# Rework of the hand-over from the attention phase to the expert phase: last unit's counting, ranking and totals, order of the last root and gate work, and an early Silu table load

A Trainium2 kernel in raw Bass, reviewed for correctness before it was run.

## The reference

~~~python
import numpy as np
import jax
import jax.numpy as jnp
def _softmax(x, axis=-1):
    return jax.nn.softmax(x, axis=axis)
def _gelu(x):
    return jax.nn.gelu(x, approximate=True)
def _silu(x):
    return jax.nn.silu(x)
def _sigmoid(x):
    return jax.nn.sigmoid(x)
def _layernorm(x, axis=-1, eps=1e-05):
    m = jnp.mean(x, axis=axis, keepdims=True)
    v = jnp.var(x, axis=axis, keepdims=True)
    return (x - m) / jnp.sqrt(v + eps)
def _scatter_add(tgt, idx, src, axis=0):
    return tgt.at[idx].add(src)
def _segment_sum(src, seg, n):
    return jax.ops.segment_sum(src, seg, n)
kernel_name = 'mk_flamingo_gated_d1_seqx_r8_1ed11f'
def setup_inputs(seed: int=0):
    np.random.seed(seed)
    _w = jnp.asarray
    def _rec_inputs():
        import jax
        import jax.numpy as jnp
        _rk = jax.random.key(seed)
        x = 7.22e-05 + 1 * jax.random.normal(jax.random.fold_in(_rk, 1), (32, 128, 128), jnp.float32)
        _lenS = 128 - jax.random.randint(jax.random.fold_in(_rk, 7), (32,), 0, max(1, 128 // 4) + 1, jnp.int32)
        _lenS2 = 128 - jax.random.randint(jax.random.fold_in(_rk, 8), (32,), 0, max(1, 128 // 4) + 1, jnp.int32)
        _ctx_1024P = jax.random.normal(jax.random.fold_in(_rk, 11), (32, 16, 128), jnp.float32)
        _ctx_1024c = jax.random.dirichlet(jax.random.fold_in(_rk, 511), 0.3 * jnp.ones((16,), jnp.float32), (32, 128))
        _ctx_1024t = jnp.einsum('bsk,bkd->bsd', _ctx_1024c, _ctx_1024P)
        _ctx_1024t = _ctx_1024t * jax.lax.rsqrt(jnp.mean(jnp.square(_ctx_1024t)) + 1e-12) * 0.953939
        ctx_1024 = 4.13588e-05 + 0.999923 * (_ctx_1024t + 0.3 * jax.random.normal(jax.random.fold_in(_rk, 611), (32, 128, 128), jnp.float32))
        _g = jax.random.normal(jax.random.fold_in(_rk, 9001), (2, 1), jnp.float32)
        _g = jnp.sign(_g) * jnp.maximum(jnp.abs(_g), 1.0) + (_g == 0) * 1.0
        g_xattn = _g[0]
        g_ffn = _g[1]
        return (x, ctx_1024, g_xattn, g_ffn)
    x, ctx_1024, g_xattn, g_ffn = _rec_inputs()
    def _L0_xattn_setup():
        import jax, jax.numpy as jnp
        import numpy as np
        import math
        B, Q, K = (4, 256, 256)
        D_QUERY = D_KEY = 128
        N_HEAD, D_HIDDEN, D_OUT = (16, 64, 128)
        def _xavier(key, shape):
            fan_out, fan_in = shape
            a = math.sqrt(6.0 / (fan_in + fan_out))
            return jax.random.uniform(key, shape, jnp.float32, -a, a)
        key = jax.random.key(seed)
        ks = jax.random.split(key, 6)
        query = jax.random.normal(ks[0], (B, Q, D_QUERY), jnp.float32)
        key_t = jax.random.normal(ks[1], (B, K, D_KEY), jnp.float32)
        value = jax.random.normal(ks[2], (B, K, D_KEY), jnp.float32)
        Wq = _xavier(ks[3], (N_HEAD * D_HIDDEN, D_QUERY))
        Wk = _xavier(ks[4], (N_HEAD * D_HIDDEN, D_KEY))
        Wv = _xavier(ks[5], (N_HEAD * D_HIDDEN, D_KEY))
        ko = jax.random.split(ks[5], 2)
        Wo = 0.02 * jax.random.normal(ko[0], (D_OUT, N_HEAD * D_HIDDEN), jnp.float32)
        bo = 0.02 * jax.random.normal(ko[1], (D_OUT,), jnp.float32)
        return {'query': query, 'key': key_t, 'value': value, 'Wq': Wq, 'Wk': Wk, 'Wv': Wv, 'Wo': Wo, 'bo': bo}
    _L0_xattn_all = _L0_xattn_setup()
    _L0_xattn_in = {k: v for k, v in _L0_xattn_all.items() if k in ('Wq', 'Wk', 'Wv', 'Wo', 'bo')}
    del _L0_xattn_all
    def _L0_ffn_setup():
        import jax, jax.numpy as jnp
        import numpy as np
        TOP_K = 2
        key = jax.random.key(seed)
        k0, k1, k2, k3, k4 = jax.random.split(key, 5)
        B, S, D, H, E = (4, 256, 128, 256, 8)
        x = jax.random.normal(k0, (B, S, D), dtype=jnp.float32)
        router_w = jax.random.normal(k1, (E, D), dtype=jnp.float32) * D ** (-0.5)
        w_gate = jax.random.normal(k2, (E, D, H), dtype=jnp.float32) * D ** (-0.5)
        w_up = jax.random.normal(k3, (E, D, H), dtype=jnp.float32) * D ** (-0.5)
        w_down = jax.random.normal(k4, (E, H, D), dtype=jnp.float32) * H ** (-0.5)
        return {'x': x, 'router_w': router_w, 'w_gate': w_gate, 'w_up': w_up, 'w_down': w_down}
    _L0_ffn_all = _L0_ffn_setup()
    _L0_ffn_in = {k: v for k, v in _L0_ffn_all.items() if k in ('router_w', 'w_gate', 'w_up', 'w_down')}
    del _L0_ffn_all
    return {'x': x, 'ctx_1024': ctx_1024, 'g_xattn': g_xattn, 'g_ffn': g_ffn, 'L0_xattn_Wq': _L0_xattn_in['Wq'], 'L0_xattn_Wk': _L0_xattn_in['Wk'], 'L0_xattn_Wv': _L0_xattn_in['Wv'], 'L0_xattn_Wo': _L0_xattn_in['Wo'], 'L0_xattn_bo': _L0_xattn_in['bo'], 'L0_ffn_router_w': _L0_ffn_in['router_w'], 'L0_ffn_w_gate': _L0_ffn_in['w_gate'], 'L0_ffn_w_up': _L0_ffn_in['w_up'], 'L0_ffn_w_down': _L0_ffn_in['w_down']}
def reference(x, ctx_1024, g_xattn, g_ffn, L0_xattn_Wq, L0_xattn_Wk, L0_xattn_Wv, L0_xattn_Wo, L0_xattn_bo, L0_ffn_router_w, L0_ffn_w_gate, L0_ffn_w_up, L0_ffn_w_down):
    import jax
    import jax.numpy as jnp
    def _L0_xattn_ref(query, key, value, Wq, Wk, Wv, Wo, bo):
        import jax, jax.numpy as jnp
        import numpy as np
        import math
        B, Q, K = (4, 256, 256)
        D_QUERY = D_KEY = 128
        N_HEAD, D_HIDDEN, D_OUT = (16, 64, 128)
        def _xavier(key, shape):
            fan_out, fan_in = shape
            a = math.sqrt(6.0 / (fan_in + fan_out))
            return jax.random.uniform(key, shape, jnp.float32, -a, a)
        scaling = 1.0 / math.sqrt(D_HIDDEN)
        b, q = query.shape[:2]
        k = key.shape[1]
        qh = (query @ Wq.T).reshape(b, q, N_HEAD, D_HIDDEN) * scaling
        kh = (key @ Wk.T).reshape(b, k, N_HEAD, D_HIDDEN)
        vh = (value @ Wv.T).reshape(b, k, N_HEAD, D_HIDDEN)
        attn = jnp.einsum('bqhd,bkhd->bhqk', qh, kh)
        attn = jax.nn.softmax(attn, axis=-1)
        out = jnp.einsum('bhqk,bkhd->bqhd', attn, vh).reshape(b, q, N_HEAD * D_HIDDEN)
        return out @ Wo.T + bo
    def _L0_ffn_ref(x, router_w, w_gate, w_up, w_down):
        import jax, jax.numpy as jnp
        import numpy as np
        TOP_K = 2
        B, S, D = x.shape
        E = router_w.shape[0]
        xt = x.reshape(-1, D)
        logits = xt @ router_w.T
        topk_vals, topk_idx = jax.lax.top_k(logits, TOP_K)
        g = jax.nn.sigmoid(topk_vals)
        g = g / (g.sum(axis=-1, keepdims=True) + 1e-10)
        out = jnp.zeros_like(xt)
        for e in range(E):
            ge = jnp.sum(jnp.where(topk_idx == e, g, jnp.zeros_like(g)), axis=-1)
            h = jax.nn.silu(xt @ w_gate[e]) * (xt @ w_up[e])
            out = out + ge[:, None] * (h @ w_down[e])
        return out.reshape(B, S, D)
    x = x + jnp.tanh(g_xattn[0]) * _L0_xattn_ref(_layernorm(x, axis=-1), ctx_1024, ctx_1024, L0_xattn_Wq, L0_xattn_Wk, L0_xattn_Wv, L0_xattn_Wo, L0_xattn_bo)
    x = x + jnp.tanh(g_ffn[0]) * _L0_ffn_ref(_layernorm(x, axis=-1), L0_ffn_router_w, L0_ffn_w_gate, L0_ffn_w_up, L0_ffn_w_down)
    return x
_drawn_inputs = setup_inputs
def setup_inputs(seed=0):
    import zlib
    import numpy as np
    out = dict(_drawn_inputs(seed))
    spreads = {}
    factors = {}
    for name, (base, spread) in spreads.items():
        noise = np.random.default_rng([zlib.crc32(name.encode()), seed]).standard_normal(out[name].shape)
        drawn = base * np.exp(spread * noise) if base else spread * noise
        out[name] = jnp.asarray(drawn.astype(out[name].dtype))
    for name, factor in factors.items():
        out[name] = (out[name] * factor).astype(out[name].dtype)
    return out
~~~

## The kernel before

This version passed the check below.

Parts that the change does not touch are left out, as marked.

~~~python
from contextlib import ExitStack
import concourse.bass as bass
from concourse import mybir
F32 = mybir.dt.float32
F32R = mybir.dt.float32r
U32 = mybir.dt.uint32
I32 = mybir.dt.int32
ALU = mybir.AluOpType
ACT = mybir.ActivationFunctionType
AX = mybir.AxisListType
P = 128
B = 32
H, HD = 16, 64
NCH = H * HD // P
E, F = 8, 256
FC = F // P
EPS = 1e-5
ROOT_STEPS = 5
SCALE = 1.0 / HD ** 0.5
UB = 2
BU = 2
BB = UB * BU
OB = 2
STEPS = BB * OB
NBODY = B // BB
NOCT = B * OB
NUNIT = B // UB
K = 2
TOKENS = B * P
REGION = TOKENS + P
NOF = TOKENS // P
NT = TOKENS * K // P + E
RING = 8
BEHIND = 2
NTB = NT // RING
DEST, GATE, ROW = P, P + 1, P + 2
NOWHERE = K * TOKENS
assert NT % RING == 0
GT = 4
NG = B // GT
SPARE = E
PLAN_STEPS = 12
CONSTS = 17
def fills_at(j, first, last):
    q, bb, even = j % (UB * OB), j // OB, j % OB == 0
    slots = {"A": [], "B": [], "C": []}
# ... lines 47 to 68 left out
    return slots
def fills_of(first, last):
    return [(j, s, n) for j in range(STEPS) for s, parts in fills_at(j, first, last).items() for n, _ in enumerate(parts)]
PROLOGUE = [(name, part) for name, parts in
            [("WQ", 2), ("WK", 2), ("XT", 1), ("QK", 8), ("WO", 2), ("VO", 4), ("RW", 1), ("V", 1)] for part in range(parts)]
AHEAD = len(PROLOGUE)
N_FIRST = len(fills_of(True, False))
N_MID = len(fills_of(False, False))
N_LAST = len(fills_of(False, True))
assert N_MID % 2 == 0
BASE = AHEAD + N_FIRST - N_MID
TAIL = BASE + N_MID * (NBODY - 1) + N_LAST
# ... lines 81 to 87 left out
class Body:
    def __init__(self, it, first=False, last=False, second=False):
        self.it, self.first, self.last, self.second = it, first, last, second
        self.plan = fills_of(first, last)
    def slot(self, j, s):
        return [(name, part, bb, self.fill(self.plan.index((j, s, n))))
                for n, (name, part, bb) in enumerate(fills_at(j, self.first, self.last)[s])]
    def fill(self, at):
        return Fill(AHEAD + at) if self.first else Fill(BASE + at, self.it)
    def find(self, name, part, steps):
# ... lines 98 to 121 left out
def build(nc, x, ctxt, g_xattn, g_ffn, Wq, Wk, Wv, Wo, bo, router_w, w_gate, w_up, w_down, out, sorted_rows, results):
    with ExitStack() as ctx:
        def sb(name, shape, dt=F32):
            return ctx.enter_context(nc.sbuf_tensor(name, shape, dt))
        def ps(name):
            return ctx.enter_context(nc.psum_tensor(name, [P, 512], F32))
        def sem(name):
            return ctx.enter_context(nc.semaphore(name))
# ... lines 130 to 234 left out
        pj_moved = [sem(f"pj_moved{i}") for i in range(2)]
        w_hi_ready = sem("w_hi_ready")
        xcT_hi_ready = sem("xcT_hi_ready")
        scored = [sem(f"scored{c}") for c in "ab"]
        max_ready = [sem(f"max_ready{c}") for c in "ab"]
        exp_ready = [sem(f"exp_ready{c}") for c in "ab"]
        probs_ready = [sem(f"probs_ready{c}") for c in "ab"]
        transposed = [sem(f"transposed{c}") for c in "ab"]
        probsT_ready = [sem(f"probsT_ready{c}") for c in "ab"]
        pv_done = [sem(f"pv_done{c}") for c in "ab"]
        rden_ready = [sem(f"rden_ready{c}") for c in "ab"]
        x1_ready, stats2, agg2, rstd2, x2_ready = (sem(s) for s in ("x1_ready", "stats2", "agg2", "rstd2", "x2_ready"))
        top_ready, topi_ready, topf_ready, chosen_ready = (
            sem(n) for n in ("top_ready", "topi_ready", "topf_ready", "chosen_ready"))
        count_chain, counted_ready = sem("count_chain"), sem("counted_ready")
        slots_ready = sem("slots_ready")
        gate_exp, gate_chain, gates_done = sem("gate_exp"), sem("gate_chain"), sem("gates_done")
        dest_ready = sem("dest_ready")
        scattered = [sem(f"scattered{i}") for i in range(BU)]
        spare_written = sem("spare_written")
        pads_written = sem("pads_written")
        plan = sem("plan")
        xt_loaded = [sem(f"xt_loaded{i}") for i in range(RING)]
        xt_turned, xt_hi_ready, xt_ready = sem("xt_turned"), sem("xt_hi_ready"), sem("xt_ready")
        gu_done, silu_ready, hid_ready = sem("gu_done"), sem("silu_ready"), sem("hid_ready")
        hid_turned, hidT_ready, down_done = sem("hid_turned"), sem("hidT_ready"), sem("down_done")
        y_ready = sem("y_ready")
        y_scattered = [sem(f"y_scattered{i}") for i in range(RING)]
        y12_loaded = [sem(f"y12_loaded{i}") for i in range(NG)]
        part_ready, total_ready = sem("part_ready"), sem("total_ready")
        out_stored = sem("out_stored")
        passed = sem("passed")
        block = ctx.enter_context(nc.Block())
        def load_values(table, engine, most):
            return nc.values_load_multi_w_load_instructions(
                table, engines=[engine], min_val=0, max_val=most,
                skip_runtime_bounds_check_because="the tables' entries are clamped where they are made")[1]
        def projected(name, part, us):
            if name == "QK":
                return qkT[:, us % 2, part % 2, part // 2 * 2:part // 2 * 2 + 2, :].rearrange("p c t -> p (c t)")
            return v[:, part // 4, part % 4 * 4:part % 4 * 4 + 4, :].rearrange("p h d -> p (h d)")
        def wait_moved(eng, fills):
            for bank in range(2):
# ... lines 278 to 283 left out
        FIRST, SECOND, LAST = Body(0, first=True), Body(1, second=True), Body(NBODY - 1, last=True)
        @block.sync
        def _(sp):
# ... lines 287 to 317 left out
            for us in range(BU):
                sp.wait_ge(scattered[us], 16 * UB * K * NUNIT // BU)
            sp.wait_ge(pads_written, 16 * E)
            sp.wait_ge(spare_written, 16)
            def load_tiles(it, first=False):
                starts = load_values(first_row[0:1, bass.ds(it * RING, RING)], mybir.EngineType.SP,
                                     E * REGION + (SPARE - 1) * P)
# ... lines 325 to 344 left out
        def _(pool):
# ... lines 346 to 349 left out
            nc.gpsimd.memset(minus_half[:, :], -0.5).then_inc(consts_ready, 1)
            def inverse_root(k, n, counted, agg, chain, done, var, ve, rs, nt):
                at = [0]
                def step(op, last=False):
                    if last:
                        return op.then_inc(done, 1)
                    op.then_inc(chain, 1)
                    at[0] += 1
                    wait_apart(pool, chain, ROOT_STEPS * k + at[0])
                wait_apart(pool, agg, counted)
                step(nc.gpsimd.tensor_scalar(ve, var, EPS, None, ALU.add))
                step(nc.gpsimd.tensor_tensor(rs, ve, minus_half[:, 0:n], ALU.pow))
# ... lines 362 to 365 left out
            def root_x(u):
                inverse_root(u, UB, UB * (u + 1), agg1, root1, rstd1, mv1[:, :, 1], ve1[:, :], rs1[:, :], nt1[:, :])
            def root_x2(b):
                inverse_root(b, 1, b + 1, agg2, root2, rstd2, mv2[:, 1:2], ve2[:, :], rs2[:, :], nt2[:, :])
            pool.wait_ge(consts_ready, 2)
            root_x(0)
            nc.gpsimd.memset(ones[:, :], 1.0).then_inc(consts_ready, 1)
            nc.gpsimd.memset(before[:, :], 1.0).then_inc(consts_ready, 1)
            nc.gpsimd.memset(upto[:, :, :], 1.0).then_inc(consts_ready, 1)
            nc.gpsimd.memset(pad_rows[:, :, :], 0.0).then_inc(consts_ready, 1)
            nc.gpsimd.memset(expert_of[:, 0:BEHIND], 0).then_inc(consts_ready, 1)
            def iota(t, pattern, channel=0):
                nc.gpsimd.iota(t, pattern, base=0, channel_multiplier=channel,
                               allow_small_or_imprecise_dtypes=True).then_inc(consts_ready, 1)
            iota(iota_e[:, :], [[1, E]])
            iota(dest[:, :, :], [[P, B], [TOKENS, K]], 1)
# ... lines 382 to 393 left out
            def residual(u, par, arrived):
                pool.wait_ge(x_loaded[par], arrived)
                nc.gpsimd.tensor_tensor(x1_all[:, bass.ds(u * (UB * P), UB * P)].rearrange("p (b d) -> p b d", b=UB),
                                        x_in[par][:, :, :], bo_t[:, :].unsqueeze(1).to_broadcast([P, UB, P]),
                                        ALU.add).then_inc(xb_ready, 1)
            def count_unit(u, us):
                pool.wait_ge(chosen_ready, u + 1)
                if not (isinstance(u, int) and u == 0):
                    pool.wait_ge(slots_ready, u)
                nc.gpsimd.tensor_tensor(count[:, :, :], chosen[:, us, :, 0, :], chosen[:, us, :, 1, :], ALU.add)\
                  .then_inc(count_chain, 1)
                nc.gpsimd.tensor_copy(counted[:, 0, :], counted[:, UB, :]).then_inc(count_chain, 1)
                for b in range(UB):
                    pool.wait_ge(count_chain, (UB + 1) * u + (2 + b))
                    nc.gpsimd.tensor_tensor(counted[:, b + 1, :], counted[:, b, :], count[:, b, :], ALU.add)\
                      .then_inc(count_chain if b < UB - 1 else counted_ready, 1)
            def scatter_unit(u, us, earlier):
# ... lines 411 to 416 left out
                pool.wait_ge(x2_ready, UB * (u + 1))
                wait_apart(pool, slots_ready, u + 1)
                for b in range(UB):
                    for k in range(K):
# ... lines 421 to 432 left out
                nc.gpsimd.tensor_tensor(wgu_lo[:, e, :], gu_stage[e], wgu_hi[:, e, :].bitcast(F32),
                                        ALU.subtract).then_inc(gu_split, 1)
            def body(bd):
                for j in range(STEPS):
                    if j % OB == 0 and not (bd.first and j == 0):
                        root_x2(bd.batch(j // OB - 1))
                    if j % 4 == 2 and not (bd.first and j < 4):
                        count_unit(bd.unit(j // 4 - 1), (j // 4 + 1) % BU)
                    if j % 4 == 2 and not bd.last:
                        residual(bd.unit(j // 4 + 2), j // 4, 16 * bd.it + 32)
                    if j % 4 == 0 and not bd.last:
                        root_x(bd.unit(j // 4 + 2))
                    if j % 4 == 3:
                        us = j // 4
                        ru = bd.unit(us - 1)
                        if not (bd.first and us == 0):
                            scatter_unit(ru, (us + 1) % BU, None if bd.first or (bd.second and us == 0) else
                                         16 * UB * K * (bd.it + (us - 1)))
            body(FIRST)
            body(SECOND)
            with pool.Fori(2, NBODY - 1) as it:
                body(Body(it))
            body(LAST)
            root_x2(B - 1)
            count_unit(NUNIT - 1, BU - 1)
            scatter_unit(NUNIT - 1, BU - 1, 16 * UB * K * (NBODY - 1))
            def scatter_results(it):
                for r in range(RING):
                    wait_apart(pool, y_ready, RING * it + (r + 1))
                    nc.gpsimd.indirect_dma_start(results, bass.IndirectOffsetOnAxis(xt[:, r, DEST:DEST + 1].bitcast(U32), axis=0),
                                                 y[:, r, :], None)\
                      .then_inc(y_scattered[r], 16)
            with pool.Fori(0, NTB) as it:
                scatter_results(it)
        @block.scalar
        def _(act):
            act.dma_start(gates[:, 0:1], g_xattn.partition_broadcast(P)).then_inc(small_loaded, 16)
            act.dma_start(gates[:, 1:2], g_ffn.partition_broadcast(P)).then_inc(small_loaded, 16)
            act.dma_start(bo_b[:, :], bo.partition_broadcast(P)).then_inc(small_loaded, 16)
            act.dma_start(rw_in[:, :], router_w).then_inc(small_loaded, 16)
            for w in range(2):
                for half in range(2):
                    f = prologue_fill("WQ" if w == 0 else "WK", half)
                    act.wait_ge(pj_full, f.full)
                    nc.scalar.copy(w_hi[w][:, half * 512:half * 512 + 512], pj[f.bank][:, :]).then_inc(w_hi_ready, 1)
            act.wait_ge(small_loaded, 64)
            nc.scalar.activation(tgates[:, :], gates[:, :], ACT.Tanh).then_inc(gates_ready, 1)
            def high_values(part):
                f = prologue_fill("VO", part)
                act.wait_ge(pj_full, f.full)
                nc.scalar.copy(wvo_hi[:, part * 512:part * 512 + 512], pj[f.bank][:, :]).then_inc(w_hi_ready, 1)
            def move(name, part, f, us, when=None):
                if name not in ("XT", "QK", "V", "X2T") or name in ("QK", "V") and on_vector(when, part):
                    return
                act.wait_ge(pj_full, f.full)
                if name == "XT":
                    nc.scalar.copy(xcT_hi[:, :], pj[f.bank][:, :]).then_inc(xcT_hi_ready, 1)
# ... lines 490 to 494 left out
                elif name == "X2T":
                    nc.scalar.copy(x2T[:, :], pj[f.bank][:, 0:P]).then_inc(pj_moved[f.bank], 1)
            def exp_quad(n, c, par, early=False):
                if not early:
                    act.wait_ge(transposed[c], n - 1)
                    act.wait_ge(probs_ready[c], n)
                act.wait_ge(max_ready[c], n + 1)
                for i in range(4):
                    op = nc.scalar.activation(p_buf[:, c, par, i * P:(i + 1) * P], s_ps[c][:, i * P:(i + 1) * P], ACT.Exp,
                                              bias=neg_max[c][:, i:i + 1], scale=1.0, accum_out=sums[c][:, i:i + 1])
                op.then_inc(exp_ready[c], 1)
            def move_transposed(n, c, par, early=False):
                act.wait_ge(transposed[c], n + 1)
                if not early:
                    act.wait_ge(pv_done[c], n - 1)
                nc.scalar.copy(pT_buf[:, c, par, :], t_ps[c][:, :]).then_inc(probsT_ready[c], 1)
            def gate_exps(u, us):
                act.wait_ge(chosen_ready, u + 1)
                nc.scalar.activation(g_exp[:, us, :, :], topv[:, us, :, 0:K], ACT.Exp, scale=-1.0).then_inc(gate_exp, 1)
            move("XT", 0, prologue_fill("XT", 0), 0)
# ... lines 515 to 521 left out
            def body(bd):
                for j in range(STEPS):
# ... lines 524 to 530 left out
                        exp_quad(n + 1, 0, (j + 1) % 2, early=bd.first and j == 0)
                    for c in range(2):
                        move_transposed(n, c, j % 2, early=bd.first and j < 2)
                    run("B")
                    if more:
                        exp_quad(n + 1, 1, (j + 1) % 2, early=bd.first and j == 0)
                    run("C")
                    if j % 4 == 2 and not (bd.first and j < 4):
                        gate_exps(bd.unit(j // 4 - 1), (j // 4 + 1) % BU)
            body(FIRST)
            with act.Fori(1, NBODY - 1) as it:
                body(Body(it))
            body(LAST)
            move("X2T", 0, Fill(TAIL), None)
            gate_exps(NUNIT - 1, BU - 1)
            def high(t, r):
                act.wait_ge(xt_turned, t + 1)
                if not (isinstance(t, int) and t < 2):
                    act.wait_ge(gu_done, t - 1)
                nc.scalar.copy(xtT_hi[:, r % 2, :], xt_ps[r % 2][:, 0:P]).then_inc(xt_hi_ready, 1)
            def gate(t, r):
                act.wait_ge(gu_done, t + 1)
                if not (isinstance(t, int) and t < 2):
                    act.wait_ge(hid_ready, t - 1)
                nc.scalar.activation(silu[:, r % 2, :], gu_ps[r % 2][:, 0:F], ACT.Silu).then_inc(silu_ready, 1)
            def move_hidden(t, r):
                act.wait_ge(hid_turned, t + 1)
                if not (isinstance(t, int) and t < 2):
                    act.wait_ge(down_done, t - 1)
                nc.scalar.copy(hidT[:, r % 2, :], ht_ps[r % 2][:, 0:F]).then_inc(hidT_ready, 1)
            def tiles_body(it, first=False, last=False):
                for r in range(RING):
                    t = RING * it + r
                    if not (last and r == RING - 1):
                        high(t + 1, r + 1)
                    gate(t, r)
                    if not (first and r == 0):
                        move_hidden(t - 1, r - 1)
            high(0, 0)
            tiles_body(0, first=True)
            with act.Fori(1, NTB - 1) as it:
                tiles_body(it)
# ... lines 573 to 575 left out
        def _(pe):
            def claim(f):
                if f.before is not None:
                    pe.wait_ge(pj_moved[f.bank], f.before)
                return pj[f.bank]
            pe.wait_ge(ident_ready, 1)
            def turn_weights(name, w):
                pe.wait_ge(w_loaded[w], 16)
                for half in range(2):
                    f = prologue_fill(name, half)
                    bank = claim(f)
                    for c in range(4):
                        mm = nc.tensor.transpose(bank[:, c * P:(c + 1) * P], w_stage[w][:, 4 * half + c, :], ident[:, :])
                    mm.then_inc(pj_full, 1)
            def value_weights(part):
                f = prologue_fill("VO", part)
                bank = claim(f)
                for i in range(4):
                    c, row = part // 2 * 4 + i, slice(part % 2 * HD, (part % 2 + 1) * HD)
                    mm = nc.tensor.matmul(bank[:, i * P:(i + 1) * P], w_stage[2][row, c, :], woT[row, c, :],
                                          start=True, stop=True)
                mm.then_inc(pj_full, 1)
            def product(outp, lhs, rhs):
                (lh, ll), (rh, rl) = lhs, rhs
                nc.tensor.matmul(outp, ll, rh, start=True, stop=False)
                nc.tensor.matmul(outp, lh, rl, start=False, stop=False)
                return nc.tensor.matmul(outp, lh, rh, start=False, stop=True)
            def fill(name, part, b, f, us, bd):
                bank = claim(f)
                if name == "XT":
                    u = us if bd is None else bd.unit(us)
                    pe.wait_ge(xn_ready, u + 1)
                    pe.wait_ge(c_loaded[us % 2], 16 * (0 if bd is None else bd.it) + 16 * (us // 2 + 1))
                    for i in range(UB):
                        mm = nc.tensor.transpose(bank[:, (UB + i) * P:(UB + i + 1) * P], c_in[us % 2][:, i, :], ident[:, :])
                    mm.then_inc(ctxT_taken, 1)
                    for i in range(UB):
                        mm = nc.tensor.transpose(bank[:, i * P:(i + 1) * P], xn[us % 2][:, i, :], ident[:, :])
                elif name == "QK":
                    if part == 0:
                        wait_moved(pe, [prologue_fill("XT", 0) if bd is None else bd.ahead("XT", 0, us)])
                    src = slice(0, UB * P) if part % 2 == 0 else slice(UB * P, 2 * UB * P)
                    for i in range(2):
                        c = part // 2 * 2 + i
                        w = part % 2
                        mm = product(bank[:, i * 256:i * 256 + 256],
                                     [t[:, c * P:(c + 1) * P] for t in (w_hi[w], w_lo[w])],
                                     [t[:, src] for t in (xcT_hi, xcT_lo)])
                elif name == "V":
                    tok = slice((UB + part // 4) * P, (UB + part // 4 + 1) * P)
                    feat = slice(part % 4 * 512, part % 4 * 512 + 512)
                    mm = product(bank[:, :], [t[:, tok] for t in (xcT_hi, xcT_lo)], [t[:, feat] for t in (wvo_hi, wvo_lo)])
                elif name == "X2T":
                    pe.wait_ge(x2_ready, b + 1)
                    mm = nc.tensor.transpose(bank[:, 0:P], rows[:, us % BB, 0, 0:P], ident[:, :])
                elif name == "LG":
                    mm = nc.tensor.matmul(bank[:, 0:E], x2T[:, :], rwT[:, :], start=True, stop=True)
                elif name == "RK":
                    pe.wait_ge(counted_ready, b + 1)
                    nc.tensor.matmul(bank[:, 0:UB * E], before[:, :], count[:, :, :].rearrange("p b e -> p (b e)"),
                                     start=True, stop=False)
                    mm = nc.tensor.matmul(bank[:, 0:UB * E], ones[:, :],
                                          counted[:, 0:UB, :].rearrange("p b e -> p (b e)"), start=False, stop=True)
                elif name == "CT":
                    mm = nc.tensor.matmul(bank[:, 0:E], ones[:, :], counted[:, UB, :], start=True, stop=True)
                mm.then_inc(pj_full, 1)
            def scores(n, bs, o, us, needs, first=False):
                wait_moved(pe, needs)
                for c in range(2):
                    if not first:
                        pe.wait_ge(exp_ready[c], n)
                q, k = (qkT[:, us % 2, w, :, :] for w in range(2))
                tok = slice(bs * P, (bs + 1) * P)
                for i in range(4):
                    for c in range(2):
                        rows = slice(c * HD, (c + 1) * HD)
                        mm = nc.tensor.matmul(s_ps[c][:, i * P:(i + 1) * P], q[rows, 4 * o + i, tok],
                                              k[rows, 4 * o + i, tok], start=True, stop=True)
                        if i == 3:
                            mm.then_inc(scored[c], 1)
            def transposes(n, par, first=False):
                for c in range(2):
                    pe.wait_ge(probs_ready[c], n + 1)
                    if not first:
                        pe.wait_ge(probsT_ready[c], n)
                    for i in range(4):
                        mm = nc.tensor.transpose(t_ps[c][:, i * P:(i + 1) * P], p_buf[:, c, par, i * P:(i + 1) * P],
                                                 ident[:, :])
                    mm.then_inc(transposed[c], 1)
            def values(n, b, slot, o, par, needs, early=False):
                wait_moved(pe, needs)
                if o == 0 and not early:
                    pe.wait_ge(x1_ready, b - 1)
                for c in range(2):
                    pe.wait_ge(probsT_ready[c], n + 1)
                    for i in range(4):
                        mm = nc.tensor.matmul(o_ps[slot][:, 0:P], pT_buf[:, c, par, i * P:(i + 1) * P],
                                              v[:, slot, 8 * o + 4 * c + i, :], start=o == 0 and c == 0 and i == 0,
                                              stop=o == OB - 1 and c == 1 and i == 3)
                    mm.then_inc(pv_done[c], 1)
            turn_weights("WQ", 0)
            turn_weights("WK", 1)
# ... lines 678 to 689 left out
            pe.wait_ge(small_loaded, 64)
            nc.tensor.transpose(bank[:, 0:E], rw_in[:, :], ident[0:E, 0:E]).then_inc(pj_full, 1)
            wait_moved(pe, [prologue_fill("VO", part) for part in range(4)] + [prologue_fill("RW", 0)])
            fill("V", 0, None, prologue_fill("V", 0), 0, None)
            pe.wait_ge(consts_ready, CONSTS)
            def body(bd):
                for j in range(STEPS):
# ... lines 697 to 701 left out
                    def run(s):
                        for name, part, bb, f in bd.slot(j, s):
# ... lines 704 to 707 left out
                            elif bb is not None:
                                fill(name, part, bd.batch(bb), f, bb, bd)
                            else:
                                fill(name, part, None, f, bd.unit_of(name, part, j), bd)
                    run("A")
                    transposes(n, j % 2, first=bd.first and j == 0)
                    run("B")
                    bb, o = divmod(j, OB)
                    values(n, bd.batch(bb), bb % UB, o, j % 2,
                           [bd.ahead("V", 4 * (bb % UB) + 2 * o + h, j // 4) for h in range(2)], early=bd.first and bb < UB)
                    run("C")
            body(FIRST)
            with pe.Fori(1, NBODY - 1) as it:
                body(Body(it))
            body(LAST)
            fill("X2T", 0, B - 1, Fill(TAIL), BB - 1, None)
            wait_moved(pe, [Fill(TAIL)])
            fill("LG", 0, B - 1, Fill(TAIL + 1), None, None)
            fill("RK", 0, NUNIT - 1, Fill(TAIL + 2), None, None)
            fill("CT", 0, None, Fill(TAIL + 3), None, None)
            pe.wait_ge(gu_split, E)
            pe.wait_ge(wd_loaded, 16)
            pe.wait_ge(plan, PLAN_STEPS)
            for c in range(2):
                pe.wait_ge(exp_ready[c], NOCT)
                pe.wait_ge(probsT_ready[c], NOCT)
            pe.wait_ge(x1_ready, B)
            wait_moved(pe, [Fill(TAIL + 2), Fill(TAIL + 3)])
            def turn(t, r, arrived):
                pe.wait_ge(xt_loaded[r % RING], arrived)
                if not (isinstance(t, int) and t < 2):
                    pe.wait_ge(xt_ready, t - 1)
                nc.tensor.transpose(xt_ps[r % 2][:, 0:P], xt[:, r % RING, 0:P], ident[:, :]).then_inc(xt_turned, 1)
            wgu_flat = [w[:, :, :].rearrange("p e f -> p (e f)") for w in (wgu_hi, wgu_lo)]
            wd_flat = wd[:, :, :, :].rearrange("p e c d -> p (e c d)")
# ... lines 743 to 748 left out
            def turn_hidden(t, r):
# ... lines 750 to 752 left out
                for c in range(FC):
                    mm = nc.tensor.transpose(ht_ps[r % 2][:, c * P:(c + 1) * P], hid[:, r % 2, c * P:(c + 1) * P], ident[:, :])
                mm.then_inc(hid_turned, 1)
            def down(t, r, e):
                pe.wait_ge(hidT_ready, t + 1)
                if not (isinstance(t, int) and t < 2):
                    pe.wait_ge(y_ready, t - 1)
                for c in range(FC):
                    mm = nc.tensor.matmul(y_ps[r % 2][:, 0:P], hidT[:, r % 2, c * P:(c + 1) * P],
                                          wd_flat[:, bass.ds(e * (FC * P) + c * P, P)], start=c == 0, stop=c == FC - 1)
                mm.then_inc(down_done, 1)
            def tiles_body(it, first=False, last=False):
                experts = load_values(expert_of[0:1, bass.ds(it * RING, BEHIND + RING)], mybir.EngineType.PE, E - 1)
                for r in range(RING):
# ... lines 767 to 784 left out
        def _(dve):
# ... lines 786 to 807 left out
            def select(u, us, logits):
# ... lines 809 to 820 left out
                nc.vector.tensor_tensor(chosen[:, us, :, :, :],
                                        iota_e[:, :].unsqueeze(1).unsqueeze(1).to_broadcast([P, UB, K, E]),
                                        topf[:, :, :].unsqueeze(3).to_broadcast([P, UB, K, E]), ALU.is_equal)\
                  .then_inc(chosen_ready, 1)
            def gate_unit(u, us, earlier):
                dve.wait_ge(gate_exp, u + 1)
                nc.vector.tensor_scalar(g_exp[:, us, :, :], g_exp[:, us, :, :], 1.0, None, ALU.add).then_inc(gate_chain, 1)
                dve.wait_ge(gate_chain, 4 * u + 1)
                nc.vector.reciprocal(g_sig[:, :, :], g_exp[:, us, :, :]).then_inc(gate_chain, 1)
                dve.wait_ge(gate_chain, 4 * u + 2)
                nc.vector.scalar_tensor_tensor(out=g_sum[:, :], in0=g_sig[:, :, 0], scalar=1e-10, in1=g_sig[:, :, 1],
                                               op0=ALU.add, op1=ALU.add).then_inc(gate_chain, 1)
                dve.wait_ge(gate_chain, 4 * u + 3)
                nc.vector.reciprocal(g_sum[:, :], g_sum[:, :]).then_inc(gate_chain, 1)
# ... lines 835 to 849 left out
            dve.wait_ge(gates_ready, 1)
            nc.vector.tensor_scalar(bo_t[:, :], bo_b[:, :], tgates[:, 0:1], None, ALU.mult).then_inc(bias_ready, 1)
            def low_values(part):
                at = slice(part * 512, part * 512 + 512)
                dve.wait_ge(w_hi_ready, 4 + part + 1)
                low_part(prologue_fill("VO", part), wvo_lo[:, at], wvo_hi[:, at])
            def move(name, part, b, f, u, when=None, us=0):
# ... lines 857 to 871 left out
                elif name == "RK":
                    dve.wait_ge(pj_full, f.full)
                    rank = pj[f.bank][:, 0:UB * E].rearrange("p (b e) -> p b e", e=E)
                    nc.vector.tensor_tensor(ranked[:, :, :, :], rank.unsqueeze(2).to_broadcast([P, UB, K, E]),
                                            chosen[:, u, :, :, :], ALU.mult).then_inc(pj_moved[f.bank], 1)
                    dve.wait_ge(pj_moved[f.bank], f.moved)
                    with nc.allow_low_precision(reason="whole numbers below 2^24 are exact in float32"):
                        nc.vector.tensor_reduce(slot[:, u, :, :], ranked[:, :, :, :], AX.X, ALU.add).then_inc(slots_ready, 1)
            def add_attention(b, par):
                x1 = x1_all[:, bass.ds(b * P, P)]
                dve.wait_ge(pv_done[1], OB * (b + 1))
                dve.wait_ge(xb_ready, NUNIT if isinstance(b, int) and b == B - 1 else b // UB + 1)
                nc.vector.scalar_tensor_tensor(out=x1, in0=o_ps[par][:, 0:P], scalar=tgates[:, 0:1], in1=x1,
                                               op0=ALU.mult, op1=ALU.add).then_inc(x1_ready, 1)
                wait_apart(dve, x1_ready, b + 1)
                nc.vector.bn_stats(st2[:, :], x1).then_inc(stats2, 1)
                wait_apart(dve, stats2, b + 1)
                nc.vector.bn_aggr(mv2[:, :], st2[:, :]).then_inc(agg2, 1)
            def find_max(n, c):
                s = s_ps[c][:, :].rearrange("p (h k) -> p h k", h=4)
                dve.wait_ge(scored[c], n + 1)
                nc.vector.tensor_reduce(neg_max[c][:, :], s, AX.X, ALU.max, negate=True).then_inc(max_ready[c], 1)
            def normalize(n, c, par):
                p = p_buf[:, c, par, :].rearrange("p (h k) -> p h k", h=4)
# ... lines 896 to 919 left out
            def body(bd):
                for j in range(STEPS):
# ... lines 922 to 948 left out
                    if j % OB == 0 and not (bd.first and bb < 0):
                        norm_x2(bd.batch(bb), bb % BB, None if bd.first or (bd.second and bb < 0) else
                                16 * UB * K * (bd.it + (-1 if bb < 0 else 0)))
                    if j % 4 == 1 and not bd.last:
                        norm_x(bd.unit(j // 4 + 2), j // 4)
                    if j % 4 == 0 and not bd.last:
                        us = j // 4
                        stats_x(bd.unit(us + 2), us, 16 * bd.it + 32)
            body(FIRST)
            body(SECOND)
            with dve.Fori(2, NBODY - 1) as it:
                body(Body(it))
            body(LAST)
            norm_x2(B - 1, BB - 1, 16 * UB * K * (NBODY - 1))
            move("LG", 0, B - 1, Fill(TAIL + 1), BB - 1)
            select(NUNIT - 1, BU - 1, [LAST.find("LG", 0, [STEPS - 1]), Fill(TAIL + 1)])
            move("RK", 0, NUNIT - 1, Fill(TAIL + 2), BU - 1)
            gate_unit(NUNIT - 1, BU - 1, None)
            steps = [0]
            def step(op):
                op.then_inc(plan, 1)
                steps[0] += 1
                dve.wait_ge(plan, steps[0])
            f = Fill(TAIL + 3)
            dve.wait_ge(pj_full, f.full)
            step(nc.vector.tensor_copy(pads_at[:, :], pj[f.bank][:, 0:E]))
            nc.vector.tensor_tensor(ends[:, :], pj[f.bank][:, 0:E], region_at[:, :], ALU.subtract)\
              .then_inc(pj_moved[f.bank], 1)
            dve.wait_ge(pj_moved[f.bank], f.moved)
            step(nc.vector.tensor_tensor(tiles_tmp[:, :, :], ends[:, :].unsqueeze(2).to_broadcast([P, E, NOF]),
                                         thresholds[:, :, :], ALU.is_gt))
            step(nc.vector.tensor_reduce(tiles[:, :], tiles_tmp[:, :, :], AX.X, ALU.add))
            step(nc.vector.tensor_tensor(tiles_tmp2[:, :, :], tiles[:, :].unsqueeze(1).to_broadcast([P, E, E]),
                                         upto[:, :, :], ALU.mult))
            step(nc.vector.tensor_reduce(tiles_upto[:, :], tiles_tmp2[:, :, :], AX.X, ALU.add))
# ... lines 984 to 1005 left out
            def gated(t, r, earlier):
# ... lines 1007 to 1009 left out
                nc.vector.tensor_scalar(y[:, r % RING, :], y_ps[r % 2][:, 0:P], xt[:, r % RING, GATE:GATE + 1], None,
                                        ALU.mult).then_inc(y_ready, 1)
            def tiles_body(it, first=False, last=False, second=False):
                for r in range(RING):
                    t = RING * it + r
# ... lines 1015 to 1028 left out
            for g in range(NG):
# ... lines 1030 to 1033 left out
                dve.wait_ge(part_ready, g + 1)
                nc.vector.tensor_tensor(both[:, 1, :], both[:, 0, :], both[:, 1, :], ALU.add).then_inc(total_ready, 1)
_INS = ["x", "ctx_1024", "g_xattn", "g_ffn", "L0_xattn_Wq", "L0_xattn_Wk", "L0_xattn_Wv", "L0_xattn_Wo", "L0_xattn_bo",
        "L0_ffn_router_w", "L0_ffn_w_gate", "L0_ffn_w_up", "L0_ffn_w_down"]
def kernel(**inputs):
# ... lines 1039 to 1044 left out
    for name in _INS:
        a = _np.ascontiguousarray(inputs[name])
        arrays[f"in_{name}"] = a
        args.append(nc.dram_tensor(f"in_{name}", a.shape, _mybir.dt.from_np(a.dtype), kind="ExternalInput").ap())
    args.append(nc.dram_tensor("out_0", (B, P, P), F32, kind="ExternalOutput").ap())
    args.append(nc.dram_tensor("sorted_rows", (E * REGION + SPARE * P, ROW), F32, kind="Internal").ap())
    args.append(nc.dram_tensor("results", (NOWHERE + (E + SPARE) * P, P), F32, kind="Internal").ap())
# ... lines 1052 to 1055 left out
~~~

## The change

The change shortens the serial tail between the attention loop and the expert tiles. The last unit's per-expert counts are added on the Vector engine straight after the selection, and the running sums that GpSimd used to build are folded into extra accumulating matmuls for the last ranks and the totals. GpSimd computes the last batch's inverse root before it scatters the previous unit, and the gates are computed while the rank matmuls run. A one-column Silu on ScalarE brings in the activation table before the first expert tile needs it.

~~~diff
--- before.py
+++ after.py
@@ -246,8 +246,9 @@
         x1_ready, stats2, agg2, rstd2, x2_ready = (sem(s) for s in ("x1_ready", "stats2", "agg2", "rstd2", "x2_ready"))
         top_ready, topi_ready, topf_ready, chosen_ready = (
             sem(n) for n in ("top_ready", "topi_ready", "topf_ready", "chosen_ready"))
         count_chain, counted_ready = sem("count_chain"), sem("counted_ready")
+        last_count = sem("last_count")
         slots_ready = sem("slots_ready")
         gate_exp, gate_chain, gates_done = sem("gate_exp"), sem("gate_chain"), sem("gates_done")
         dest_ready = sem("dest_ready")
         scattered = [sem(f"scattered{i}") for i in range(BU)]
@@ -255,8 +256,9 @@
         pads_written = sem("pads_written")
         plan = sem("plan")
         xt_loaded = [sem(f"xt_loaded{i}") for i in range(RING)]
         xt_turned, xt_hi_ready, xt_ready = sem("xt_turned"), sem("xt_hi_ready"), sem("xt_ready")
+        table_in = sem("table_in")
         gu_done, silu_ready, hid_ready = sem("gu_done"), sem("silu_ready"), sem("hid_ready")
         hid_turned, hidT_ready, down_done = sem("hid_turned"), sem("hidT_ready"), sem("down_done")
         y_ready = sem("y_ready")
         y_scattered = [sem(f"y_scattered{i}") for i in range(RING)]
@@ -444,18 +446,18 @@
                         root_x(bd.unit(j // 4 + 2))
                     if j % 4 == 3:
                         us = j // 4
                         ru = bd.unit(us - 1)
+                        if bd.last and us == BU - 1:
+                            root_x2(B - 1)
                         if not (bd.first and us == 0):
                             scatter_unit(ru, (us + 1) % BU, None if bd.first or (bd.second and us == 0) else
                                          16 * UB * K * (bd.it + (us - 1)))
             body(FIRST)
             body(SECOND)
             with pool.Fori(2, NBODY - 1) as it:
                 body(Body(it))
             body(LAST)
-            root_x2(B - 1)
-            count_unit(NUNIT - 1, BU - 1)
             scatter_unit(NUNIT - 1, BU - 1, 16 * UB * K * (NBODY - 1))
             def scatter_results(it):
                 for r in range(RING):
                     wait_apart(pool, y_ready, RING * it + (r + 1))
@@ -542,15 +544,18 @@
                 body(Body(it))
             body(LAST)
             move("X2T", 0, Fill(TAIL), None)
             gate_exps(NUNIT - 1, BU - 1)
+            nc.scalar.activation(silu[:, 0, 0:1], tgates[:, 0:1], ACT.Silu).then_inc(table_in, 1)
             def high(t, r):
                 act.wait_ge(xt_turned, t + 1)
                 if not (isinstance(t, int) and t < 2):
                     act.wait_ge(gu_done, t - 1)
                 nc.scalar.copy(xtT_hi[:, r % 2, :], xt_ps[r % 2][:, 0:P]).then_inc(xt_hi_ready, 1)
             def gate(t, r):
                 act.wait_ge(gu_done, t + 1)
+                if isinstance(t, int) and t == 0:
+                    act.wait_ge(table_in, 1)
                 if not (isinstance(t, int) and t < 2):
                     act.wait_ge(hid_ready, t - 1)
                 nc.scalar.activation(silu[:, r % 2, :], gu_ps[r % 2][:, 0:F], ACT.Silu).then_inc(silu_ready, 1)
             def move_hidden(t, r):
@@ -599,8 +604,10 @@
                 (lh, ll), (rh, rl) = lhs, rhs
                 nc.tensor.matmul(outp, ll, rh, start=True, stop=False)
                 nc.tensor.matmul(outp, lh, rl, start=False, stop=False)
                 return nc.tensor.matmul(outp, lh, rh, start=False, stop=True)
+            def so_far():
+                return counted[:, UB, :].unsqueeze(1).to_broadcast([P, UB, E])
             def fill(name, part, b, f, us, bd):
                 bank = claim(f)
                 if name == "XT":
                     u = us if bd is None else bd.unit(us)
@@ -635,10 +642,18 @@
                     nc.tensor.matmul(bank[:, 0:UB * E], before[:, :], count[:, :, :].rearrange("p b e -> p (b e)"),
                                      start=True, stop=False)
                     mm = nc.tensor.matmul(bank[:, 0:UB * E], ones[:, :],
                                           counted[:, 0:UB, :].rearrange("p b e -> p (b e)"), start=False, stop=True)
+                elif name == "LAST RK":
+                    pe.wait_ge(last_count, 1)
+                    nc.tensor.matmul(bank[:, 0:UB * E], before[:, :], count[:, :, :].rearrange("p b e -> p (b e)"),
+                                     start=True, stop=False)
+                    nc.tensor.matmul(bank[:, E:UB * E], ones[:, :], count[:, 0, :], start=False, stop=False)
+                    mm = nc.tensor.matmul(bank[:, 0:UB * E], ones[:, :], so_far(), start=False, stop=True)
                 elif name == "CT":
-                    mm = nc.tensor.matmul(bank[:, 0:E], ones[:, :], counted[:, UB, :], start=True, stop=True)
+                    for i in range(UB):
+                        nc.tensor.matmul(bank[:, 0:E], ones[:, :], count[:, i, :], start=i == 0, stop=False)
+                    mm = nc.tensor.matmul(bank[:, 0:E], ones[:, :], counted[:, UB, :], start=False, stop=True)
                 mm.then_inc(pj_full, 1)
             def scores(n, bs, o, us, needs, first=False):
                 wait_moved(pe, needs)
                 for c in range(2):
@@ -722,9 +737,9 @@
             body(LAST)
             fill("X2T", 0, B - 1, Fill(TAIL), BB - 1, None)
             wait_moved(pe, [Fill(TAIL)])
             fill("LG", 0, B - 1, Fill(TAIL + 1), None, None)
-            fill("RK", 0, NUNIT - 1, Fill(TAIL + 2), None, None)
+            fill("LAST RK", 0, NUNIT - 1, Fill(TAIL + 2), None, None)
             fill("CT", 0, None, Fill(TAIL + 3), None, None)
             pe.wait_ge(gu_split, E)
             pe.wait_ge(wd_loaded, 16)
             pe.wait_ge(plan, PLAN_STEPS)
@@ -961,10 +976,13 @@
             body(LAST)
             norm_x2(B - 1, BB - 1, 16 * UB * K * (NBODY - 1))
             move("LG", 0, B - 1, Fill(TAIL + 1), BB - 1)
             select(NUNIT - 1, BU - 1, [LAST.find("LG", 0, [STEPS - 1]), Fill(TAIL + 1)])
+            dve.wait_ge(slots_ready, NUNIT - 1)
+            nc.vector.tensor_tensor(count[:, :, :], chosen[:, BU - 1, :, 0, :], chosen[:, BU - 1, :, 1, :], ALU.add)\
+              .then_inc(last_count, 1)
+            gate_unit(NUNIT - 1, BU - 1, None)
             move("RK", 0, NUNIT - 1, Fill(TAIL + 2), BU - 1)
-            gate_unit(NUNIT - 1, BU - 1, None)
             steps = [0]
             def step(op):
                 op.then_inc(plan, 1)
                 steps[0] += 1
~~~

## The check

The check is the build for the chip, then a run in the instruction-level simulator with its race detector on. The run must end, and the outputs must be finite and agree with the reference within bounds. The ways it can end:

A. it passes
B. a data race: two accesses to the same memory (SBUF, PSUM or DRAM) that nothing orders, a PSUM bank conflict among them
C. a semaphore race: a wait that different increments can meet, or an increment or clear that is not ordered with a wait and can change what the wait sees
D. deadlock or hang: instructions wait on each other for ever, whether the build finds the cycle, the simulator stops, or the run times out
E. NaN or inf turns up in an output or on the way
F. wrong values: finite, but they differ from the reference by more than the check allows
G. a read of memory that was never written or still holds another tile's data, or an access out of bounds
H. the build refuses the kernel: no space, an operand or instruction that the hardware rules do not allow, or a check of the builder such as low-precision accumulation
I. the chip stops the program with an error

## The review, before the run

Constants: B=32, UB=2, BU=2, NUNIT=16, STEPS=8, E=8.

**`chosen` into `count` on the Vector engine (least trusted).** `select(NUNIT - 1, BU - 1, ...)` ends with the `ALU.is_equal` write of `chosen[:, us, :, :, :]`, which does `.then_inc(chosen_ready, 1)`. Nothing in `select` waits for it. The next Vector instructions are `dve.wait_ge(slots_ready, NUNIT - 1)` and the new add, which reads `chosen[:, BU - 1, :, 0, :]` and `chosen[:, BU - 1, :, 1, :]`. Those are the bytes just written.

The value 15 of `slots_ready` comes from the rank reduction of unit 14, inside `body(LAST)`. That precedes this `select`, so the wait is already met and says nothing about the `is_equal`. The old reader, `count_unit` on GpSimd, began with `pool.wait_ge(chosen_ready, u + 1)`. That wait was lost in the move; `chosen_ready >= 16` is needed here.

Program order on one engine is not enough. The Trainium skill's VectorE page reports that the drain between Vector operations does not make a same-engine read-after-write safe without a semaphore. The passing version follows this:
- `gate_unit` waits on `gate_chain` between its operations.
- The rank move waits on `pj_moved` before reading `ranked`.
- `step` waits on `plan` after each operation.
- `add_attention` waits on `x1_ready` and `stats2`.

The new ScalarE code also guards a same-engine rewrite with `table_in`. The race detector should therefore report the unordered write and read of `chosen`.

**`count` reuse: safe.** GpSimd's last write and reads of `count` (unit 14) precede `counted_ready`=15. PE waits for that before its rank matmuls, and the Vector engine waits `pj_full` for them before `slots_ready` reaches 15. PE reads the new value after `pe.wait_ge(last_count, 1)`, with one increment.

**`counted`: safe.** PE has already waited for 15, and `counted[:, UB, :]` is not rewritten afterwards.

**Rank arithmetic: right.** Block 0 gets `before`·count0 + ones·previous. Block 1 gets `before`·count1 + ones·count0 + ones·previous. `bank[:, E:UB*E]` is columns 8 to 15, matching `count[:, 0, :]`. Only the first matmul starts the group. CT adds count0, count1 and the previous total. The numbers are small integers, exact in fp32.

**`so_far()`.** The moving operand is [P, 2, 8] with a zero step, against a [P, 16] output. The element counts agree. A strict shape check in the builder is a small risk.

**PSUM banks.** TAIL+2 and TAIL+3 keep their order and one `pj_moved` each. Moving `gate_unit` ahead of the rank move does not change either bank's order.

**`gate_unit` earlier.** It waits `gate_exp` 16, which ScalarE raises after `chosen_ready` 16. PE's LG fill does not depend on it, so there is no cycle. `norm_x2(B - 1, ...)` has already waited for the slot's earlier scatters, so `None` still holds. The rank move's later read of `chosen` is ordered through `gate_exp`.

**`root_x2(B - 1)` at j=7 of LAST.** It waits `agg2` 32, from the last `add_attention`. The Vector work before it needs scatters up to unit 13, issued at j=3, and `root_x2(B - 2)` from j=6. None needs the scatter of unit 14, now behind the root, so there is no deadlock. `root2` is still counted in batch order, and `rs2` reuse is ordered by `agg2` as before.

**Early Silu.** `tgates` was written by ScalarE itself, but the Vector engine waited `gates_ready` and later raised semaphores ScalarE waits on, so the read is ordered. The overwrite of `silu[:, 0, 0:1]` waits `table_in` 1 in `gate(0, 0)`. Any sharing of `silu`'s storage would be in lines not shown.

**Semaphores.** `last_count` and `table_in` have one increment and one waiter each. `count_chain` and `counted_ready` end one unit lower, and no shown wait needs the old totals.

Chances: A 9%, B 81%, C 1%, D 2%, E 1%, F 2%, G 1%, H 3%, I 0%.

Forecast: B

## The result

The version failed with a data race.

~~~text
RaceCondition: Single-core race (core 0)
READ(chosen) without proper synchronization with prior op WRITE(chosen) which is DVE instruction #1075, but this READ is only synchronized with DVE instructions through #1074.
Prior Instruction I-6219 : DVE TensorTensor wait:S[topf_ready]>=16 out=[dt.float32@chosen_set+32:[[64, 128], [1, 32]]] in=[dt.float32@iota_e_set:[[8, 128], [0, 2], [0, 2], [1, 8]], dt.float32@topf_set:[[4, 128], [1, 4], [0, 8]]] op=AluOpType.is_equal  update:S[chosen_ready]++1
Current Instruction I-6221 : DVE TensorTensor wait:S[slots_ready]>=15 out=[dt.float32@count_set:[[16, 128], [1, 16]]] in=[dt.float32@chosen_set+32:[[64, 128], [16, 2], [1, 8]], dt.float32@chosen_set+40:[[64, 128], [16, 2], [1, 8]]] op=AluOpType.add  update:S[last_count]++1
~~~

## The repair

A later version passed the same check. Against the failing version:

~~~diff
--- before.py
+++ after.py
@@ -972,18 +972,19 @@
             body(FIRST)
             body(SECOND)
             with dve.Fori(2, NBODY - 1) as it:
                 body(Body(it))
             body(LAST)
             norm_x2(B - 1, BB - 1, 16 * UB * K * (NBODY - 1))
             move("LG", 0, B - 1, Fill(TAIL + 1), BB - 1)
             select(NUNIT - 1, BU - 1, [LAST.find("LG", 0, [STEPS - 1]), Fill(TAIL + 1)])
             dve.wait_ge(slots_ready, NUNIT - 1)
+            dve.wait_ge(chosen_ready, NUNIT)
             nc.vector.tensor_tensor(count[:, :, :], chosen[:, BU - 1, :, 0, :], chosen[:, BU - 1, :, 1, :], ALU.add)\
               .then_inc(last_count, 1)
             gate_unit(NUNIT - 1, BU - 1, None)
             move("RK", 0, NUNIT - 1, Fill(TAIL + 2), BU - 1)
             steps = [0]
             def step(op):
                 op.then_inc(plan, 1)
                 steps[0] += 1
                 dve.wait_ge(plan, steps[0])
~~~

## Why

**The fault.** The last operation of `select` writes `chosen[:, us, :, :, :]` with `ALU.is_equal` and marks its completion with `.then_inc(chosen_ready, 1)`. The change places a reader of those bytes on the same engine, right after the call to `select`:

- `dve.wait_ge(slots_ready, NUNIT - 1)`
- `nc.vector.tensor_tensor(count[:, :, :], chosen[:, BU - 1, :, 0, :], chosen[:, BU - 1, :, 1, :], ALU.add)`

The wait is on the wrong event. `slots_ready` rises once per unit, at that unit's rank reduction. NUNIT is 16, so the value 15 stands for units 0 to 14. Unit 15's ranks are moved after the add, so 15 cannot say anything about unit 15's `is_equal`. The wait serves another purpose: through `pj_full` it shows that the rank matmuls of unit 14 have finished with `count`.

**The message.** The prior instruction waits on `topf_ready` 16 and writes `chosen_set+32` with 32 elements per partition. One unit's set is UB\*K\*E = 2\*2\*8 = 32 elements, so offset 32 is slot 1, which is `BU - 1`. The current instruction reads runs of 8 at offsets 32, 48, 40 and 56. Together these are exactly the 32 elements just written. Its only wait is `slots_ready` at 15. The checker found it ordered behind the Vector engine through #1074, while the write is #1075, so it is one instruction short. The printed text does not name which wait supplied #1074.

**How the order was lost.** Before the change GpSimd made this sum in `count_unit`, which starts with `pool.wait_ge(chosen_ready, u + 1)`. The tail's rank move read `chosen` only after `pj_full`, and PE's rank matmuls waited for `counted_ready`, which GpSimd raised after that same wait. Moving the sum to the Vector engine kept the protection of `count` and dropped the one for `chosen`.

**The repair.** It adds one line before the add: `dve.wait_ge(chosen_ready, NUNIT)`. `select` adds one to `chosen_ready` per unit, so 16 is reached only when unit 15's `is_equal` has completed. That instruction comes earlier in the same queue and does not depend on the add, so the wait cannot block itself. The line orders the read behind the write itself, so it is a cure and does not merely quiet the check. The `slots_ready` wait stays for the reuse of `count`.

**What had no part in it.** The repair's diff contains nothing else, and the repaired version passed. The extra matmuls for the last ranks and the totals, the zero-step `so_far()` operand, the earlier `root_x2(B - 1)`, the earlier `gate_unit` and the early Silu with `table_in` were therefore not faults under this check.

Another order might also satisfy the checker: `gate_unit` placed before the add. It waits for `gate_exp`, which ScalarE raises after `chosen_ready` 16. This was not run.

**Not settled.** The run stopped at the race, so no output values of the failing version are shown.

## On a chip

Harm on a chip is possible but not shown: the Trainium skill's VectorE page reports stale values measured on trn2 when one Vector operation reads what the previous one wrote with no semaphore between them, though not for this instruction pair. By the code, slot 1 last held unit 13's choices, so a stale read could put wrong counts into the last ranks and the totals.

## The review in hindsight

The forecast and the cause were both right. The deciding step was to treat `chosen` and `count` as two separate hazards on the new add. The review found that `slots_ready` at 15 belongs to unit 14 and "says nothing about the `is_equal`", then compared the new reader with the old one and its `pool.wait_ge(chosen_ready, u + 1)`. It also named the value 16 that the repair uses.

It did not let program order on one engine close the question. The same kernel waits on `gate_chain`, `stats2` and `plan` between Vector operations, and the review read those as the rule that the add broke.

The places it called safe or low risk, such as `so_far()`, the earlier root and the early Silu, were borne out by the repaired version, which kept them all and passed.

## What to carry to other kernels

When an operation moves onto the engine that produces its input, check what each wait of the old reader covered before dropping it; sharing a queue does not replace it. The Trainium skill's VectorE page measures stale reads between consecutive Vector operations without a semaphore, and the race detector refused such a read here. For the moved operation, list each operand with the semaphore value that covers it: a wait that frees the output buffer for reuse need not cover the input.
